# Filler matmuls on the tensor engine during the second recurrent scan and its routing

A Trainium2 kernel in raw Bass, reviewed for correctness before it was run.

## The reference

~~~python
import numpy as np
import jax
import jax.numpy as jnp
def _softmax(x, axis=-1):
    return jax.nn.softmax(x, axis=axis)
def _gelu(x):
    return jax.nn.gelu(x, approximate=True)
def _silu(x):
    return jax.nn.silu(x)
def _sigmoid(x):
    return jax.nn.sigmoid(x)
def _layernorm(x, axis=-1, eps=1e-05):
    m = jnp.mean(x, axis=axis, keepdims=True)
    v = jnp.var(x, axis=axis, keepdims=True)
    return (x - m) / jnp.sqrt(v + eps)
def _scatter_add(tgt, idx, src, axis=0):
    return tgt.at[idx].add(src)
def _segment_sum(src, seg, n):
    return jax.ops.segment_sum(src, seg, n)
kernel_name = 'mk_adaln_attn_ffn_d1_seqx_r8_cedd83'
def setup_inputs(seed: int=0):
    np.random.seed(seed)
    _w = jnp.asarray
    def _rec_inputs():
        import jax
        import jax.numpy as jnp
        _rk = jax.random.key(seed)
        x = -1.528e-05 + 0.9999 * jax.random.normal(jax.random.fold_in(_rk, 1), (32, 128, 128), jnp.float32)
        _lenS = 128 - jax.random.randint(jax.random.fold_in(_rk, 7), (32,), 0, max(1, 128 // 4) + 1, jnp.int32)
        _lenS2 = 128 - jax.random.randint(jax.random.fold_in(_rk, 8), (32,), 0, max(1, 128 // 4) + 1, jnp.int32)
        cond_1024 = -0.00608245 + 1.00131 * jax.random.normal(jax.random.fold_in(_rk, 11), (32, 128), jnp.float32)
        return (x, cond_1024)
    x, cond_1024 = _rec_inputs()
    def _L0_cond_setup():
        import jax, jax.numpy as jnp
        import numpy as np
        LATENT = 128
        key = jax.random.key(seed)
        k1, k2, k3, k4 = jax.random.split(key, 4)
        B, T, D = (64, 64, LATENT)
        h_t = jax.random.normal(k1, (B, D), dtype=jnp.float32)
        z = jax.random.normal(k2, (B, T, D), dtype=jnp.float32)
        bound = 1.0 / np.sqrt(2 * D)
        W = jax.random.uniform(k3, (D, 2 * D), minval=-bound, maxval=bound, dtype=jnp.float32)
        b = jax.random.uniform(k4, (D,), minval=-bound, maxval=bound, dtype=jnp.float32)
        alpha = jnp.full((D,), 0.1, dtype=jnp.float32)
        return {'h_t': h_t, 'z': z, 'W': W, 'b': b, 'alpha': alpha}
    _L0_cond_all = _L0_cond_setup()
    _L0_cond_in = {k: v for k, v in _L0_cond_all.items() if k in ('W', 'b', 'alpha')}
    del _L0_cond_all
    def _L0_attn_setup():
        import jax, jax.numpy as jnp
        import numpy as np
        NUM_HEADS = 16
        MAX_REL = 128
        def _rel_embeds(table, q_len, k_len):
            dist = jnp.arange(q_len)[:, None] - jnp.arange(k_len)[None, :]
            idx = jnp.clip(dist, -MAX_REL, MAX_REL) + MAX_REL
            return table[idx]
        key = jax.random.key(seed)
        ks = jax.random.split(key, 11)
        B, T, E = (4, 128, 128)
        D = E // NUM_HEADS
        P = 2 * MAX_REL + 1
        s = 0.02
        return {'hidden_states': jax.random.normal(ks[0], (B, T, E), jnp.float32), 'Wq': jax.random.normal(ks[1], (E, E), jnp.float32) * s, 'bq': jax.random.normal(ks[2], (E,), jnp.float32) * s, 'Wk': jax.random.normal(ks[3], (E, E), jnp.float32) * s, 'bk': jax.random.normal(ks[4], (E,), jnp.float32) * s, 'Wv': jax.random.normal(ks[5], (E, E), jnp.float32) * s, 'bv': jax.random.normal(ks[6], (E,), jnp.float32) * s, 'Wo': jax.random.normal(ks[7], (E, E), jnp.float32) * s, 'bo': jax.random.normal(ks[8], (E,), jnp.float32) * s, 'rel_k_emb': jax.random.normal(ks[9], (P, D), jnp.float32) * s, 'rel_v_emb': jax.random.normal(ks[10], (P, D), jnp.float32) * s}
    _L0_attn_all = _L0_attn_setup()
    _L0_attn_in = {k: v for k, v in _L0_attn_all.items() if k in ('Wq', 'bq', 'Wk', 'bk', 'Wv', 'bv', 'Wo', 'bo', 'rel_k_emb', 'rel_v_emb')}
    del _L0_attn_all
    def _L0_cond2_setup():
        import jax, jax.numpy as jnp
        import numpy as np
        N, T, D, H = (128, 64, 128, 128)
        key = jax.random.key(seed)
        k1, k2, k3, k4 = jax.random.split(key, 4)
        x = jax.random.normal(k1, (N, T, D), dtype=jnp.float32)
        h0 = jax.random.normal(k2, (N, H), dtype=jnp.float32)
        Wx = jax.random.normal(k3, (D, H), dtype=jnp.float32) / np.sqrt(D)
        Wh = jax.random.normal(k4, (H, H), dtype=jnp.float32) / np.sqrt(H)
        b = jnp.zeros((H,), dtype=jnp.float32)
        return {'x': x, 'h0': h0, 'Wx': Wx, 'Wh': Wh, 'b': b}
    _L0_cond2_all = _L0_cond2_setup()
    _L0_cond2_in = {k: v for k, v in _L0_cond2_all.items() if k in ('Wx', 'Wh', 'b')}
    del _L0_cond2_all
    def _L0_ffn_setup():
        import jax, jax.numpy as jnp
        import numpy as np
        TOP_K = 2
        key = jax.random.key(seed)
        ks = jax.random.split(key, 5)
        B, N, C, FF, E = (2, 256, 128, 512, 8)
        x = jax.random.normal(ks[0], (B, N, C), dtype=jnp.float32)
        router_w = jax.random.normal(ks[1], (E, C), dtype=jnp.float32) * 0.02
        lim1 = np.sqrt(6.0 / (FF + C))
        expert_w1 = jax.random.uniform(ks[2], (E, FF, C), dtype=jnp.float32, minval=-lim1, maxval=lim1)
        expert_b1 = jnp.zeros((E, FF), dtype=jnp.float32)
        expert_w2 = jax.random.uniform(ks[3], (E, C, FF), dtype=jnp.float32, minval=-lim1, maxval=lim1)
        expert_b2 = jnp.zeros((E, C), dtype=jnp.float32)
        return {'x': x, 'router_w': router_w, 'expert_w1': expert_w1, 'expert_b1': expert_b1, 'expert_w2': expert_w2, 'expert_b2': expert_b2}
    _L0_ffn_all = _L0_ffn_setup()
    _L0_ffn_in = {k: v for k, v in _L0_ffn_all.items() if k in ('router_w', 'expert_w1', 'expert_b1', 'expert_w2', 'expert_b2')}
    del _L0_ffn_all
    return {'x': x, 'cond_1024': cond_1024, 'L0_cond_W': _L0_cond_in['W'], 'L0_cond_b': _L0_cond_in['b'], 'L0_cond_alpha': _L0_cond_in['alpha'], 'L0_attn_Wq': _L0_attn_in['Wq'], 'L0_attn_bq': _L0_attn_in['bq'], 'L0_attn_Wk': _L0_attn_in['Wk'], 'L0_attn_bk': _L0_attn_in['bk'], 'L0_attn_Wv': _L0_attn_in['Wv'], 'L0_attn_bv': _L0_attn_in['bv'], 'L0_attn_Wo': _L0_attn_in['Wo'], 'L0_attn_bo': _L0_attn_in['bo'], 'L0_attn_rel_k_emb': _L0_attn_in['rel_k_emb'], 'L0_attn_rel_v_emb': _L0_attn_in['rel_v_emb'], 'L0_cond2_Wx': _L0_cond2_in['Wx'], 'L0_cond2_Wh': _L0_cond2_in['Wh'], 'L0_cond2_b': _L0_cond2_in['b'], 'L0_ffn_router_w': _L0_ffn_in['router_w'], 'L0_ffn_expert_w1': _L0_ffn_in['expert_w1'], 'L0_ffn_expert_b1': _L0_ffn_in['expert_b1'], 'L0_ffn_expert_w2': _L0_ffn_in['expert_w2'], 'L0_ffn_expert_b2': _L0_ffn_in['expert_b2']}
def reference(x, cond_1024, L0_cond_W, L0_cond_b, L0_cond_alpha, L0_attn_Wq, L0_attn_bq, L0_attn_Wk, L0_attn_bk, L0_attn_Wv, L0_attn_bv, L0_attn_Wo, L0_attn_bo, L0_attn_rel_k_emb, L0_attn_rel_v_emb, L0_cond2_Wx, L0_cond2_Wh, L0_cond2_b, L0_ffn_router_w, L0_ffn_expert_w1, L0_ffn_expert_b1, L0_ffn_expert_w2, L0_ffn_expert_b2):
    import jax
    import jax.numpy as jnp
    def _L0_cond_ref(h_t, z, W, b, alpha):
        import jax, jax.numpy as jnp
        import numpy as np
        LATENT = 128
        D = h_t.shape[-1]
        Wh = W[:, :D]
        Wz = W[:, D:]
        leak = 1.0 - alpha
        def step(h, z_t):
            gate = jax.nn.sigmoid(h @ Wh.T + z_t @ Wz.T + b)
            h_new = jnp.tanh(h * leak + gate * z_t)
            return (h_new, h_new)
        _, hs = jax.lax.scan(step, h_t, jnp.swapaxes(z, 0, 1))
        return jnp.swapaxes(hs, 0, 1)
    def _L0_attn_ref(hidden_states, Wq, bq, Wk, bk, Wv, bv, Wo, bo, rel_k_emb, rel_v_emb):
        import jax, jax.numpy as jnp
        import numpy as np
        NUM_HEADS = 16
        MAX_REL = 128
        def _rel_embeds(table, q_len, k_len):
            dist = jnp.arange(q_len)[:, None] - jnp.arange(k_len)[None, :]
            idx = jnp.clip(dist, -MAX_REL, MAX_REL) + MAX_REL
            return table[idx]
        B, T, E = hidden_states.shape
        H = NUM_HEADS
        D = E // H
        scaling = jnp.sqrt(jnp.asarray(D, hidden_states.dtype))
        q = hidden_states @ Wq.T + bq
        k = hidden_states @ Wk.T + bk
        v = hidden_states @ Wv.T + bv
        qh = q.reshape(B, T, H, D).transpose(0, 2, 1, 3)
        kh = k.reshape(B, T, H, D).transpose(0, 2, 1, 3)
        vh = v.reshape(B, T, H, D).transpose(0, 2, 1, 3)
        score1 = jnp.einsum('bhqd,bhkd->bhqk', qh, kh)
        rel_k = _rel_embeds(rel_k_emb, T, T)
        s2 = jnp.einsum('bhqd,qkd->qbhk', qh, rel_k)
        s2 = s2.reshape(T, H, B, T).transpose(2, 1, 0, 3)
        scores = (score1 + s2) / scaling
        attn = jax.nn.softmax(scores, axis=-1)
        w1 = jnp.einsum('bhqk,bhkd->bhqd', attn, vh)
        rel_v = _rel_embeds(rel_v_emb, T, T)
        se = attn.reshape(B * H, T, T).transpose(1, 0, 2)
        w2 = jnp.einsum('qnk,qkd->qnd', se, rel_v)
        w2 = w2.reshape(T, H, B, D).transpose(2, 1, 0, 3)
        out = (w1 + w2).transpose(0, 2, 1, 3).reshape(B, T, E)
        return out @ Wo.T + bo
    def _L0_cond2_ref(x, h0, Wx, Wh, b):
        import jax, jax.numpy as jnp
        import numpy as np
        N, T, D, H = (128, 64, 128, 128)
        xp = jnp.einsum('ntd,dh->nth', x, Wx) + b
        def step(prev_h, xp_t):
            next_h = jnp.tanh(xp_t + prev_h @ Wh)
            return (next_h, next_h)
        _, h = jax.lax.scan(step, h0, jnp.swapaxes(xp, 0, 1))
        return jnp.swapaxes(h, 0, 1)
    def _L0_ffn_ref(x, router_w, expert_w1, expert_b1, expert_w2, expert_b2):
        import jax, jax.numpy as jnp
        import numpy as np
        TOP_K = 2
        router_logits = jnp.einsum('bnc,ec->bne', x, router_w)
        router_probs = jax.nn.softmax(router_logits, axis=-1)
        expert_weights, expert_idx = jax.lax.top_k(router_probs, TOP_K)
        expert_weights = expert_weights / (expert_weights.sum(axis=-1, keepdims=True) + 1e-09)
        h = jnp.einsum('bnc,efc->bnef', x, expert_w1) + expert_b1
        h = jax.nn.gelu(h, approximate=False)
        out_all = jnp.einsum('bnef,ecf->bnec', h, expert_w2) + expert_b2
        out_k = jnp.take_along_axis(out_all, expert_idx[..., None], axis=2)
        return (out_k * expert_weights[..., None]).sum(axis=2)
    x = x + _L0_attn_ref(_L0_cond_ref(cond_1024, x, L0_cond_W, L0_cond_b, L0_cond_alpha), L0_attn_Wq, L0_attn_bq, L0_attn_Wk, L0_attn_bk, L0_attn_Wv, L0_attn_bv, L0_attn_Wo, L0_attn_bo, L0_attn_rel_k_emb, L0_attn_rel_v_emb)
    x = x + _L0_ffn_ref(_L0_cond2_ref(x, cond_1024, L0_cond2_Wx, L0_cond2_Wh, L0_cond2_b), L0_ffn_router_w, L0_ffn_expert_w1, L0_ffn_expert_b1, L0_ffn_expert_w2, L0_ffn_expert_b2)
    return x
_drawn_inputs = setup_inputs
def setup_inputs(seed=0):
    import zlib
    import numpy as np
    out = dict(_drawn_inputs(seed))
    spreads = {'L0_cond_alpha': (0.10000000149011612, 0.6),
     'L0_cond2_b': (0.0, 0.1),
     'L0_ffn_expert_b1': (0.0, 0.1),
     'L0_ffn_expert_b2': (0.0, 0.1)}
    factors = {'L0_cond_W': 5.983,
     'L0_cond_b': 22.788,
     'L0_attn_Wq': 8.0,
     'L0_attn_bq': 21.374,
     'L0_attn_Wk': 8.0,
     'L0_attn_bk': 64.0,
     'L0_attn_Wv': 3.492,
     'L0_attn_bv': 3.392,
     'L0_attn_Wo': 2.963,
     'L0_attn_rel_k_emb': 24.8,
     'L0_attn_rel_v_emb': 8.0}
    for name, (base, spread) in spreads.items():
        noise = np.random.default_rng([zlib.crc32(name.encode()), seed]).standard_normal(out[name].shape)
        drawn = base * np.exp(spread * noise) if base else spread * noise
        out[name] = jnp.asarray(drawn.astype(out[name].dtype))
    for name, factor in factors.items():
        out[name] = (out[name] * factor).astype(out[name].dtype)
    return out
~~~

## The kernel before

This version passed the check below.

Parts that the change does not touch are left out, as marked.

~~~python
from contextlib import ExitStack
import concourse.bass as bass
from concourse import mybir
F32 = mybir.dt.float32
U32 = mybir.dt.uint32
I32 = mybir.dt.int32
ALU = mybir.AluOpType
ACT = mybir.ActivationFunctionType
AX = mybir.AxisListType
P = 128
B = 32
T = 128
D = 128
H = 16
DH = D // H
QUAD = 4
NHG = H // QUAD
BANK = 512
E = 8
FF = 512
FC = FF // P
TC = BANK // B
NCH = T // TC
JT = BANK // P
GB = 4
NG = B // GB
N = B * T
NT = N // P
CAP = N + P
NS = 72
NULL = NS - 2 * N // P
MT = NT + 1
REL = 2 * T - 1
def build(nc, a):
    with ExitStack() as ctx:
        def sb(name, shape, dt=F32):
            return ctx.enter_context(nc.sbuf_tensor(name, shape, dt))
        def sem(name):
            return ctx.enter_context(nc.semaphore(name))
        s2_dram = nc.dram_tensor("s2_scratch", (H * B, T, T), F32).ap()
        ident = sb("ident", [P, P])
        q_all = sb("q_all", [P, B, T])
        wz, wh = sb("wz", [P, D]), sb("wh", [P, D])
        wq, wk, wv, wo = (sb(n, [P, D]) for n in ("wq", "wk", "wv", "wo"))
        wx2, wh2 = sb("wx2", [P, D]), sb("wh2", [P, D])
        cols = sb("cols", [P, 6])
        bv_bc = sb("bv_bc", [P, D])
        leak = sb("leak", [P, 1])
        hs = sb("hs", [P, T, B])
        xT = q_all[:].rearrange("p b t -> p (b t)").rearrange("p (t b) -> p t b", b=B)
        TOT = hs[:].rearrange("p t b -> p (t b)").rearrange("p (b h d) -> p b h d", h=H, d=DH)
        att = ctx.enter_context(ExitStack())
        def sba(name, shape, dt=F32):
            return att.enter_context(nc.sbuf_tensor(name, shape, dt))
        k_all = sba("k_all", [P, B, T])
        KB = [sba(f"KB{i}", [P, QUAD, QUAD, T]) for i in range(2)]
        V9 = sba("V9", [P, B, H, DH + 1])
        relv = sba("relv", [P, T, DH])
        scan = ctx.enter_context(ExitStack())
        def sbs(name, shape, dt=F32):
            return scan.enter_context(nc.sbuf_tensor(name, shape, dt))
        xT1 = sbs("xT1", [P, T, B])
        h0 = sbs("h0", [P, B])
        xz = [sbs(f"xz{i}", [P, TC, B, 2]) for i in range(2)]
        gl = sbs("gl", [P, B, 2])
        pre = sbs("pre", [P, B, 2])
        mask = sbs("mask", [P, QUAD])
        RK = sbs("RK", [P, REL])
        QD = [sbs(f"QD{i}", [P, QUAD, QUAD, B]) for i in range(3)]
        SETS = 4
        stage = [sbs(f"s2stage{i}", [P, NHG, QUAD, T]) for i in range(SETS)]
        banks = ctx.enter_context(nc.psum_tensor("banks", [P, 8 * BANK], F32))
        ps = [banks[:, i * BANK:(i + 1) * BANK] for i in range(8)]
        s_scan_in = sem("scan_inputs_loaded")
        s_x = [sem(f"inputs_loaded{i}") for i in range(2)]
        s_xz = [sem(f"paired_inputs_loaded{i}") for i in range(2)]
        s_att_in = sem("projection_inputs_loaded")
        s_late = sem("attention_weights_loaded")
        s_leak = sem("leak_ready")
        s_gpre = sem("gate_sums_ready")
        s_gate = sem("gate_ready")
        s_pre = sem("tanh_input_ready")
        s_h = sem("state_ready")
        s_qps = sem("query_sums_ready")
        s_kps = sem("key_sums_ready")
        s_qd = sem("query_blocks_ready")
        s_qf = sem("queries_copied")
        s_kf = sem("keys_copied")
        s_s2 = sem("relative_scores_ready")
        s_s2c = sem("relative_scores_copied")
        s_s2w = [sem(f"relative_scores_written{i}") for i in range(SETS)]
        s_vps = sem("value_sums_ready")
        s_vf = sem("values_copied")
        s2_out = s2_dram.rearrange("(g n) q k -> n g q k", g=NHG)
        VG = B // 4
        NQ = T // QUAD
        def state(t):
            return hs[:, t, :] if t >= 0 else h0[:]
        def relk_window(j, t):
            return RK[32 * j:32 * j + 32, T - 1 - t:2 * T - 1 - t]
        def quad(G):
            return slice(QUAD * G, QUAD * G + QUAD)
        with nc.Block() as block:
            @block.sync
            def _(sp):
                for dst, src in ((wz[:], a["wz"]), (wh[:], a["wh"]), (h0[:], a["condT"]), (cols[:], a["cols"])):
                    sp.dma_start(dst, src).then_inc(s_scan_in, 16)
                sp.dma_start(xT1[:, 0:TC, :], a["xT"][:, 0:TC, :]).then_inc(s_x[0], 16)
                sp.dma_start(xz[0][:], a["xz"][:, 0:TC]).then_inc(s_xz[0], 16)
                sp.dma_start(RK[:], a["rk"]).then_inc(s_att_in, 16)
                for dst, src in ((mask[:], a["mask"]), (wq[:], a["wq"]), (wk[:], a["wk"])):
                    sp.dma_start(dst, src).then_inc(s_att_in, 16)
                sp.dma_start(xT1[:, TC:, :], a["xT"][:, TC:, :]).then_inc(s_x[1], 16)
                sp.dma_start(xz[1][:], a["xz"][:, TC:2 * TC]).then_inc(s_xz[1], 16)
                win = bass.AP(a["relv"].tensor, 0, [[DH, P], [1, T * DH]])
                sp.dma_start(relv[:].rearrange("p q d -> p (q d)"), win).then_inc(s_late, 16)
                for dst, src in ((wv[:], a["wv"]), (wo[:], a["wo"]), (wx2[:], a["wx2"]), (wh2[:], a["wh2"]),
                                 (ident[:], a["ident"]), (bv_bc[:], a["bv"].partition_broadcast(P))):
                    sp.dma_start(dst, src).then_inc(s_late, 16)
                for G in range(NQ):
                    m = (G + 1) // QUAD
                    if (G + 1) % QUAD == 0 and 1 <= m < NCH - 1:
                        sp.wait_ge(s_pre, m * TC)
                        sp.dma_start(xz[(m + 1) % 2][:], a["xz"][:, (m + 1) * TC:(m + 2) * TC])\
                          .then_inc(s_xz[(m + 1) % 2], 16)
                    sp.wait_ge(s_s2c, 2 * G + 2)
                    sp.dma_start(s2_out[:, :, quad(G), :], stage[G % SETS][:]).then_inc(s_s2w[G % SETS], 16)
                for s in range(SETS):
                    sp.wait_ge(s_s2w[s], 16 * (NQ // SETS))
                sp.wait_ge(s_late, 16 * 7)
            @block.tensor
            def _(pe):
                pe.wait_ge(s_scan_in, 16 * 4)
                def project(w, bank, G):
                    return pe.matmul(ps[bank][:, 0:QUAD * B], w[:], hs[:, quad(G), :], start=True, stop=True)
                def input_sums(G):
                    if G == 0 or G == QUAD:
                        pe.wait_ge(s_x[G // QUAD], 16)
                    pe.matmul(ps[G % 2][:, 0:QUAD * B], wz[:], xT1[:, quad(G), :], start=True, stop=False,
                              skip_group_check=True)
                def query_sums(G):
                    if G == 0:
# ... lines 143 to 150 left out
                def scores(t):
# ... lines 152 to 156 left out
                    for j in range(QUAD):
                        mm = pe.matmul(ps[4 + j][:, tl * T:(tl + 1) * T],
                                       QD[G % 3][32 * j:32 * j + 32, tl].rearrange("p h b -> p (h b)"),
                                       relk_window(j, t), start=True, stop=True, tile_position=(32 * j, 0))
                    if tl == QUAD - 1:
                        mm.then_inc(s_s2, 1)
                input_sums(0)
                for t in range(T):
                    SG, k = t // QUAD, t % QUAD
                    G = SG - 2
                    if t:
                        pe.wait_ge(s_h, t)
                    pe.matmul(ps[SG % 2][:, k * B:(k + 1) * B], wh[:], state(t - 1), start=False, stop=True,
                              skip_group_check=True).then_inc(s_gpre, 1)
                    if k == 0 and SG >= 1:
                        query_sums(SG - 1)
# ... lines 173 to 192 left out
                for g in range(VG):
                    if g >= 2:
                        pe.wait_ge(s_vf, g - 1)
                    for j in range(4):
                        mm = pe.matmul(ps[g % 2][:, j * D:(j + 1) * D], hs[:, :, 4 * g + j], wv[:],
                                       start=True, stop=True)
                    mm.then_inc(s_vps, 1)
            @block.scalar
# ... lines 201 to 225 left out
            def _(dve):
# ... lines 227 to 246 left out
                for t in range(T):
                    SG, k = t // QUAD, t % QUAD
                    G = SG - 2
# ... lines 250 to 276 left out
        with ExitStack() as st4:
            def sb4(name, shape, dt=F32):
                return st4.enter_context(nc.sbuf_tensor(name, shape, dt))
            HH = H // 2
            UG = 2 * GB
            NU = NG * UG
            RING = 4
            LEAD = 3
            PAIRS = B // 2
            QL = 32
            QJ = T // QL
            JOBS = 4
            QPJ = QL // JOBS
            GBH = GB * H
            PT = [sb4(f"PT{i}", [P, GBH // 2, T // 2, 2, 2]) for i in range(2)]
# ... lines 292 to 331 left out
            with nc.Block() as block:
# ... lines 333 to 386 left out
                def _(pe):
                    def content_scores(U):
# ... lines 389 to 394 left out
                        for j in range(2 * half, 2 * half + 2):
                            mm = pe.matmul(ps[j][:], q_all[32 * j:32 * j + 32, b, :],
                                           KB[g % 2][32 * j:32 * j + 32, :, b % GB, :], start=True, stop=True,
                                           tile_position=(32 * j, 0))
                        mm.then_inc(s_s1, 1)
                    def turn_scores(U):
                        pe.wait_ge(s_sub, U + 1)
                        for x in range(2):
# ... lines 403 to 405 left out
                            for j in range(4):
                                mm = pe.transpose(blocked[:, j // 2, j % 2], sc[U % RING][:, 4 * x + j, :], ident[:])
                            mm.then_inc(s_tr, 1)
                    def value_product(b):
                        S = 2 * b + 2
# ... lines 411 to 415 left out
                        for h in range(H):
                            i, j = h // QJ, h % QJ
                            bh = b % GB * H + h
                            mm = pe.matmul(ps[6][32 * j:32 * j + DH + 1, i * T:(i + 1) * T], V9[:, b, h, :],
                                           PT[b // GB % 2][:, bh // 2, :, bh % 2, :], start=True, stop=True,
                                           tile_position=(0, 32 * j))
                        mm.then_inc(s_w1, 1)
                    def relative_product(g, k, bank):
                        for ql in range(k * QPJ, (k + 1) * QPJ):
                            for j in range(QJ):
                                q = QL * j + ql
                                mm = pe.matmul(ps[bank][32 * j:32 * j + DH, ql % QPJ * GBH:(ql % QPJ + 1) * GBH],
                                               relv[:, T - 1 - q, :], PT[g % 2][:, :, q // 2, :, q % 2],
                                               start=True, stop=True, tile_position=(0, 32 * j))
                        mm.then_inc(s_w2, 1)
                    def turn_values(b):
# ... lines 432 to 434 left out
                        for i in range(4):
                            mm = pe.transpose(ps[7][:, i * T:(i + 1) * T], w1e[:, i * T:(i + 1) * T], ident[:])
                        mm.then_inc(s_w1t, 1)
                    for U in range(LEAD):
# ... lines 439 to 535 left out
                        if g >= 1 and s % 2:
                            copy_relative(g - 1, s // 2, 6, s_e6)
                    for k in range(JOBS):
                        copy_relative(NG - 1, k, k, s_e2)
        att.close()
        x1r = sb("x1r", [P, NT, D])
        with ExitStack() as st5:
            OT = st5.enter_context(nc.sbuf_tensor("OT", [P, B, T], F32))
            s_tt = sem("attention_outputs_turned")
            s_ot = sem("attention_outputs_copied")
            s_y = sem("output_projection_ready")
            s_x1 = sem("residual_ready")
            s_x1t = sem("residual_transposed")
            s_x1r = sem("residual_rows_ready")
            with nc.Block() as block:
                @block.scalar
                def _(act):
                    for c in range(NCH):
                        act.wait_ge(s_tt, c + 1)
                        act.activation(OT[:, 4 * c:4 * c + 4, :], ps[c % 4][:].rearrange("p (b t) -> p b t", t=T),
                                       ACT.Copy).then_inc(s_ot, 1)
                    for c in range(NCH):
                        act.wait_ge(s_x1t, c + 1)
                        act.activation(x1r[:, c * JT:(c + 1) * JT, :], ps[c][:].rearrange("p (j d) -> p j d", d=D),
                                       ACT.Copy).then_inc(s_x1r, 1)
                @block.tensor
                def _(pe):
                    for c in range(NCH + 1):
                        if c < NCH:
                            if c >= 4:
                                pe.wait_ge(s_ot, c - 3)
                            for j in range(4):
                                mm = pe.transpose(ps[c % 4][:, j * T:(j + 1) * T],
                                                  TOT[:, 4 * c + j].rearrange("p h d -> p (h d)"), ident[:])
                            mm.then_inc(s_tt, 1)
                        if c >= 1:
                            n = c - 1
                            pe.wait_ge(s_ot, n + 1)
                            if n >= 4:
                                pe.wait_ge(s_x1, n - 3)
                            pe.matmul(ps[4 + n % 4][:], wo[:], OT[:, 4 * n:4 * n + 4, :].rearrange("p b t -> p (b t)"),
                                      start=True, stop=True).then_inc(s_y, 1)
                    pe.wait_ge(s_x1, NCH)
                    for n in range(NCH):
                        x1 = xT[:, n * TC:(n + 1) * TC, :].rearrange("p t b -> p (t b)")
                        for j in range(JT):
                            mm = pe.transpose(ps[n][:, j * P:(j + 1) * P], x1[:, j * P:(j + 1) * P], ident[:])
                        mm.then_inc(s_x1t, 1)
                @block.vector
                def _(dve):
                    for c in range(NCH):
                        at = xT[:, :, 4 * c:4 * c + 4].rearrange("p t b -> p b t")
                        dve.wait_ge(s_y, c + 1)
                        dve.scalar_tensor_tensor(out=at, in0=ps[4 + c % 4][:].rearrange("p (b t) -> p b t", t=T),
                                                 scalar=cols[:, 4:5], in1=at,
                                                 op0=ALU.add, op1=ALU.add).then_inc(s_x1, 1)
        xg_dram = nc.dram_tensor("expert_inputs", (E * CAP + NULL * P, D + 1), F32).ap()
        yg_dram = nc.dram_tensor("expert_outputs", (2 * N + (E + NULL) * P, D), F32).ap()
        h2 = [sb(f"h2_{i}", [P, TC, B]) for i in range(2)]
        w1a = sb("w1a", [P, E, FF + FC])
        w2all = sb("w2all", [P, E, FC * D + D])
        rwT = sb("rwT", [P, E])
        upper = sb("upper", [P, P])
        ones = sb("ones", [P, P])
        iota = sb("iota", [P, E])
        ebase = sb("ebase", [P, E])
        mult = sb("mult", [P, MT])
        tri = sb("tri", [P, E, E])
        tiles = sb("tiles", [P, NS])
        padid = sb("padid", [P, E + NULL])
        destf = sb("destf", [P, 2 * JT])
        pad = sb("pad", [P, E + NULL, D + 1])
        wts = sb("wts", [P, 2, NT])
        tab = sb("tab", [P, 2, NS], I32)
        tabf = sb("tabf", [P, 2, NS])
        ends = sb("ends", [P, E], I32)
        cnt = sb("cnt", [P, E])
        ge = sb("ge", [P, NS, E])
        gm = sb("gm", [P, NS, E])
        gt = sb("gt", [P, E, MT])
        nt = sb("nt", [P, E])
        nte = sb("nte", [P, E, E])
        cum = sb("cum", [P, E])
        adj = sb("adj", [P, E])
        rows = [sb(f"rows{i}", [P, 2 * JT, D + 1]) for i in range(2)]
        slotu = [sb(f"slotu{i}", [P, 2 * JT], U32) for i in range(2)]
        top = sb("top", [P, JT, 8])
        topi = sb("topi", [P, JT, 8], U32)
        topf = sb("topf", [P, JT, 8])
        lg = sb("lg", [P, JT, E])
        lgc = sb("lgc", [P, JT, E])
        ex = sb("ex", [P, JT, E])
        small = sb("small", [P, 4, JT])
        sel = sb("sel", [P, 2, JT, E])
        both = sb("both", [P, JT, E])
        exs = sb("exs", [P, 2, JT, E])
        er = sb("er", [P, 2, JT])
        pos = sb("pos", [P, JT, E])
        offs = sb("offs", [P, JT + 1, E])
        slotf = sb("slotf", [P, 2, JT])
        s_c2 = sem("scan2_state_loaded")
        s_rin = sem("router_inputs_loaded")
        s_win = sem("expert_weights_loaded")
        s_r = sem("scan2_sums_ready")
        s_h2 = sem("scan2_state_ready")
        s_pad = sem("padding_rows_ready")
        s_null = sem("unused_tiles_written")
        s_lg = sem("logits_ready")
        s_rt = sem("state_rows_ready")
        s_v = sem("routing_chain")
        s_ea = sem("router_shift_ready")
        s_eb = sem("router_exp_ready")
        s_sel = sem("choices_ready")
        s_pos = sem("positions_ready")
        s_slot = sem("rows_and_slots_ready")
        s_sc = sem("rows_scattered")
        s_scd = sem("chunk_scattered")
        s_slotf = sem("slot_numbers_ready")
        s_init = sem("routing_start_values_set")
        s_tab = sem("tile_table_ready")
        s_end = sem("expert_ends_ready")
        s_spass2 = sem("sync_ends_wait_passed")
        s_fill = sem("padding_scattered")
        s_rpass = sem("gpsimd_routing_wait_passed")
        VLINKS = 18
        def before(r, j):
            return h2[r][:, j - 1, :] if j else h2[1 - r][:, TC - 1, :]
        def steps2(eng, step):
            step(0, 0, True, False)
            step(0, 1, True, True)
            with eng.Fori(1, NCH // 2) as i:
                for r in range(2):
                    step(i, r, True, True)
            step(NCH // 2, 0, False, True)
        with nc.Block() as block:
            @block.sync
            def _(sp):
                sp.dma_start(h2[1][:, TC - 1, :], a["condT"]).then_inc(s_c2, 16)
                for dst, src in ((rwT[:], a["rwT"]), (upper[:], a["upper"]),
                                 (iota[:], a["iota"].partition_broadcast(P)),
                                 (ebase[:], a["ebase"].partition_broadcast(P)),
                                 (mult[:], a["mult"].partition_broadcast(P)),
                                 (tri[:].rearrange("p a b -> p (a b)"), a["tri"].partition_broadcast(P)),
                                 (tiles[:], a["tiles"].partition_broadcast(P)),
                                 (padid[:], a["padid"]), (destf[:], a["dest"])):
                    sp.dma_start(dst, src).then_inc(s_rin, 16)
                sp.dma_start(w1a[:, :, 0:FF], a["w1T"]).then_inc(s_win, 16)
                sp.dma_start(w1a[:, :, FF:], a["b1c"]).then_inc(s_win, 16)
                sp.dma_start(w2all[:, :, 0:FC * D], a["w2T"].rearrange("p e f d -> p e (f d)")).then_inc(s_win, 16)
                for e in range(E):
                    sp.dma_start(w2all[:, e, FC * D:], a["b2"][e].partition_broadcast(P)).then_inc(s_win, 16)
                sp.wait_ge(s_pad, 1)
                sp.dma_start(xg_dram[E * CAP:, :].rearrange("(n p) w -> p n w", p=P), pad[:, E:, :]).then_inc(s_null, 16)
                sp.wait_ge(s_null, 16)
                sp.wait_ge(s_win, 16 * (3 + E))
                sp.wait_ge(s_end, 1)
                sp.sem_inc(s_spass2, 1)
                for e in range(E):
                    end = sp.value_load(ends[0:1, e:e + 1], min_val=0, max_val=E * CAP - P)
                    sp.dma_start(xg_dram[bass.ds(end, P), :], pad[:, e, :]).then_inc(s_fill, 16)
                sp.wait_ge(s_fill, 16 * E)
            @block.tensor
            def _(pe):
                pe.wait_ge(s_c2, 16)
                def step(i, r, scan_on, route_on):
                    m = i * 2 + r
                    o = 1 - r
                    if not scan_on:
                        pe.wait_ge(s_h2, T + 1)
                    if isinstance(m, int) and m == 1:
                        pe.wait_ge(s_rin, 144)
                        pe.wait_ge(s_init, 1)
                    for j in range(TC):
                        if scan_on:
                            t = m * TC + j
                            pe.matmul(ps[j % 2][:, 0:B], wx2[:], xT[:, bass.ds(t, 1), :], start=True, stop=False)
                            pe.wait_ge(s_h2, t + 1)
                            pe.matmul(ps[j % 2][:, 0:B], wh2[:], before(r, j), start=False, stop=True)\
                              .then_inc(s_r, 1)
                        if not route_on:
                            continue
                        c = m - 1
                        if 2 <= j < 2 + JT:
                            k = j - 2
                            if k == 0:
                                pe.wait_ge(s_slot, c + 1)
                            tile = h2[o][:].rearrange("p t b -> p (t b)")[:, k * P:(k + 1) * P]
                            mm = pe.matmul(ps[2][:, k * E:(k + 1) * E], tile, rwT[:], start=True, stop=True)
                            if k == JT - 1:
                                mm.then_inc(s_lg, 1)
                            mm = pe.transpose(ps[3][:, k * P:(k + 1) * P], tile, ident[:])
                            if k == JT - 1:
                                mm.then_inc(s_rt, 1)
                        if j == 10:
                            pe.wait_ge(s_sel, c + 1)
                            chosen = both[:].rearrange("p j e -> p (j e)")
                            pe.matmul(ps[4][:, 0:JT * E], upper[:], chosen, start=True, stop=True)
                            pe.matmul(ps[4][:, JT * E:2 * JT * E], ones[:], chosen, start=True, stop=True)\
                              .then_inc(s_pos, 1)
                steps2(pe, step)
            @block.scalar
            def _(act):
                act.sem_inc(s_h2, 1)
                act.preload_act_table_set("exp_and_others")
                act.wait_ge(s_c2, 16)
                def step(i, r, scan_on, route_on):
                    m = i * 2 + r
                    for j in range(TC):
                        if scan_on:
                            t = m * TC + j
                            act.wait_ge(s_r, t + 1)
                            act.activation(h2[r][:, j, :], ps[j % 2][:, 0:B], ACT.Tanh,
                                           bias=cols[:, 5:6]).then_inc(s_h2, 1)
                        if route_on and j == 9:
                            act.wait_ge(s_ea, m)
                            act.activation(ex[:], lg[:], ACT.Exp).then_inc(s_eb, 1)
                steps2(act, step)
            @block.gpsimd
            def _(pool):
                pool.sem_inc(s_scd, 2)
                pool.wait_ge(s_rin, 144)
                pool.memset(ones[:], 1.0)
                pool.memset(pad[:, :, 0:D], 0.0)
                pool.tensor_copy(pad[:, :, D].bitcast(U32), padid[:]).then_inc(s_pad, 1)
                def step(i, r, scan_on, route_on):
                    if not route_on:
                        return
                    m = i * 2 + r
                    c = m - 1
                    o = 1 - r
                    pool.wait_ge(s_slot, c + 2)
                    pool.sem_inc(s_rpass, 1)
                    for k in range(2 * JT):
                        pool.indirect_dma_start(xg_dram, bass.IndirectOffsetOnAxis(slotu[o][:, k:k + 1], 0),
                                                rows[o][:, k, :], None).then_inc(s_sc, 16)
                    pool.wait_ge(s_sc, (c + 1) * (16 * 2 * JT))
                    pool.sem_inc(s_scd, 1)
                steps2(pool, step)
            @block.vector
            def _(dve):
                dve.sem_inc(s_slot, 1)
                dve.wait_ge(s_rin, 144)
                dve.wait_ge(s_pad, 1)
                dve.tensor_copy(offs[:, 0, :], ebase[:]).then_inc(s_init, 1)
                dve.wait_ge(s_init, 1)
                def step(i, r, scan_on, route_on):
                    if not route_on:
                        return
                    m = i * 2 + r
                    c = m - 1
                    o = 1 - r
                    k = [0]
                    def link(op):
                        k[0] += 1
                        op.then_inc(s_v, 1)
                        dve.wait_ge(s_v, c * VLINKS + k[0])
                    def over_e(v):
                        return v.unsqueeze(len(v.shape)).broadcast_to([*v.shape, E])
                    dve.wait_ge(s_lg, c + 1)
                    link(dve.tensor_copy(lgc[:], ps[2][:, 0:JT * E].rearrange("p (j e) -> p j e", e=E)))
                    dve.tensor_reduce(small[:, 0, :], lgc[:], AX.X, ALU.max)
                    for j in range(JT):
                        op = dve.max(top[:, j, :], lgc[:, j, :])
                    link(op)
                    dve.tensor_tensor(lg[:], lgc[:], over_e(small[:, 0, :]), ALU.subtract).then_inc(s_ea, 1)
                    for j in range(JT):
                        op = dve.max_index(topi[:, j, :], top[:, j, :], lgc[:, j, :])
                    link(op)
                    link(dve.tensor_copy(topf[:], topi[:]))
                    for x in range(2):
                        op = dve.tensor_tensor(sel[:, x], iota[:].unsqueeze(1).broadcast_to([P, JT, E]),
                                               topf[:, :, x:x + 1].broadcast_to([P, JT, E]), ALU.is_equal)
                    link(op)
                    dve.tensor_tensor(both[:], sel[:, 0], sel[:, 1], ALU.add).then_inc(s_sel, 1)
                    dve.wait_ge(s_rt, c + 1)
                    dve.wait_ge(s_scd, c + 1)
                    for x in range(2):
                        dve.tensor_copy(rows[o][:, x * JT:(x + 1) * JT, 0:D], ps[3][:].rearrange("p (j d) -> p j d", d=D))
                    link(dve.tensor_copy(rows[o][:, :, D].bitcast(U32), destf[:]))
                    link(dve.tensor_scalar(destf[:], destf[:], float(BANK), None, ALU.add))
                    dve.wait_ge(s_eb, c + 1)
                    dve.tensor_reduce(small[:, 0, :], ex[:], AX.X, ALU.add)
                    link(dve.tensor_tensor(exs[:], sel[:], ex[:].unsqueeze(1).broadcast_to([P, 2, JT, E]), ALU.mult))
                    link(dve.tensor_reduce(er[:], exs[:], AX.X, ALU.add))
                    link(dve.tensor_tensor(small[:, 1, :], er[:, 0], er[:, 1], ALU.add))
                    link(dve.scalar_tensor_tensor(out=small[:, 2, :], in0=small[:, 0, :], scalar=1e-9,
                                                  in1=small[:, 1, :], op0=ALU.mult, op1=ALU.add))
                    link(dve.reciprocal(small[:, 3, :], small[:, 2, :]))
                    dve.tensor_tensor(wts[:, :, bass.ds(c * JT, JT)], er[:],
                                      small[:, 3, :].unsqueeze(1).broadcast_to([P, 2, JT]), ALU.mult)
                    dve.wait_ge(s_pos, c + 1)
                    totals = ps[4][:, JT * E:2 * JT * E].rearrange("p (j e) -> p j e", e=E)
                    for j in range(JT):
                        link(dve.tensor_tensor(offs[:, j + 1, :], offs[:, j, :], totals[:, j, :], ALU.add))
                    link(dve.tensor_tensor(pos[:], ps[4][:, 0:JT * E].rearrange("p (j e) -> p j e", e=E),
                                           offs[:, 0:JT, :], ALU.add))
                    dve.tensor_copy(offs[:, 0, :], offs[:, JT, :])
                    link(dve.tensor_tensor(exs[:], sel[:], pos[:].unsqueeze(1).broadcast_to([P, 2, JT, E]), ALU.mult))
                    assert k[0] == VLINKS, k
                    dve.tensor_reduce(slotf[:], exs[:], AX.X, ALU.add).then_inc(s_slotf, 1)
                    dve.wait_ge(s_slotf, c + 1)
                    dve.tensor_copy(slotu[o][:], slotf[:].rearrange("p x j -> p (x j)")).then_inc(s_slot, 1)
# ... lines 838 to 861 left out
        RX = 8
# ... lines 863 to 881 left out
        def over_tiles(eng, step):
            for k in range(RX):
                step(0, k, k, True, True)
            with eng.Fori(1, NS // RX - 1) as i:
                for k in range(RX):
                    step(i, k, i * RX + k, True, True)
            for k in range(RX):
                i = NS // RX - 1
                step(i, k, i * RX + k, k < RX - 1, k < RX - 2)
        with nc.Block() as block:
            @block.sync
            def _(sp):
# ... lines 894 to 901 left out
                with sp.Fori(1, NS // RX) as i:
                    for k in range(RX):
                        load(i, k, True)
            @block.tensor
            def _(pe):
                pe.sem_inc(s_up, 2)
                pe.sem_inc(s_dn, 2)
                def turn(i, k, s):
                    pe.wait_ge(s_xr[k % RX], i * 16 + 16)
                    pe.wait_ge(s_xt, s + 1)
                    pe.transpose(ps[k % 2][:, 0:P], xr[k % RX][:, 0:D], ident[:]).then_inc(s_tx, 1)
                def up(k, s):
                    pe.wait_ge(s_xt, s + 3)
                    pe.wait_ge(s_w1, s + 1)
                    pe.wait_ge(s_hid, s + 1)
                    for f in range(FC):
                        mm = pe.matmul(ps[2 + k % 2][:, f * P:(f + 1) * P], w1b[k % 2][:, f * P:(f + 1) * P], xt[k % 2][:],
                                       start=True, stop=True)
                    mm.then_inc(s_up, 1)
                turn(0, 0, 0)
# ... lines 922 to 972 left out
            def _(dve):
# ... lines 974 to 988 left out
                def step(i, k, s, has_next, has_second):
# ... lines 990 to 993 left out
                    dve.wait_ge(s_dn, s + 3)
                    if not (isinstance(i, int) and i == 0):
                        dve.wait_ge(s_ys[k], i * 16)
                    dve.wait_ge(s_w2r, s + 1)
                    dve.tensor_tensor(yr[k][:], ps[4 + k % 2][:, 0:D], w2b[k % 2][:, FC * D:], ALU.add).then_inc(s_yr, 1)
                over_tiles(dve, step)
        RY = 4
# ... lines 1001 to 1005 left out
        with nc.Block() as block:
# ... lines 1007 to 1018 left out
            def _(dve):
                dve.sem_inc(s_o1, RY)
                with dve.Fori(0, NCH // RY) as i:
                    for k in range(RY):
                        c = i * RY + k
                        dve.wait_ge(s_yb[k], i * 32 + 32)
                        for x in range(2):
                            for j in range(JT):
                                row = x1r[:, bass.ds(c * JT + j, 1), :]
                                op = dve.scalar_tensor_tensor(out=row, in0=yb[k][:, x, j, :].unsqueeze(1),
                                                              scalar=wts[:, x, bass.ds(c * JT + j, 1)], in1=row,
# ... lines 1030 to 1036 left out
            def _(act):
                with act.Fori(0, NCH // 2) as i:
                    for r in range(2):
# ... lines 1040 to 1042 left out
                        act.dma_start(a["out"].rearrange("(c j p) d -> c p j d", j=JT, p=P)[bass.ds(c, 1)]
                                      .rearrange("c p j d -> (c p) j d"), x1r[:, bass.ds(c * JT, JT), :])\
                           .then_inc(s_out[r], 16)
                for r in range(2):
                    act.wait_ge(s_out[r], 16 * (NCH // 2))
def kernel(x, cond_1024, L0_cond_W, L0_cond_b, L0_cond_alpha, L0_attn_Wq, L0_attn_bq, L0_attn_Wk, L0_attn_bk,
# ... lines 1049 to 1057 left out
    arrays = {
# ... lines 1059 to 1068 left out
        "mask": np.tile(np.eye(QUAD, dtype=np.float32), (P // QUAD, 1)),
        "relv": f(L0_attn_rel_v_emb)[REL:0:-1],
        "ident": np.eye(P, dtype=np.float32),
        "w1T": f(L0_ffn_expert_w1).transpose(2, 0, 1),
        "w2T": f(L0_ffn_expert_w2).reshape(E, D, FC, P).transpose(3, 0, 2, 1),
# ... lines 1074 to 1088 left out
    a = {n: nc.dram_tensor(f"in_{n}", v.shape, mybir.dt.from_np(v.dtype), kind="ExternalInput").ap()
         for n, v in arrays.items()}
    a["out"] = nc.dram_tensor("out_rows", (T * B, D), F32, kind="ExternalOutput").ap()
# ... lines 1092 to 1095 left out
~~~

## The change

The second scan issues small matmuls separated by waits on the scalar engine's tanh, so the tensor engine idles for much of each step and its clock can fall to half rate. The change issues a 128x128x512 bf16 matmul in the gap between the input product and the recurrent product. Its operands are bf16 views of the resident `ident` and of the first two row tiles of `x1r`, and its result goes to PSUM bank 7, which this block does not otherwise use. Steps that come right after routing matmuls skip the filler.

~~~diff
--- before.py
+++ after.py
@@ -1,8 +1,9 @@
 from contextlib import ExitStack
 import concourse.bass as bass
 from concourse import mybir
 F32 = mybir.dt.float32
+BF16 = mybir.dt.bfloat16
 U32 = mybir.dt.uint32
 I32 = mybir.dt.int32
 ALU = mybir.AluOpType
 ACT = mybir.ActivationFunctionType
@@ -657,8 +658,9 @@
         s_spass2 = sem("sync_ends_wait_passed")
         s_fill = sem("padding_scattered")
         s_rpass = sem("gpsimd_routing_wait_passed")
         VLINKS = 18
+        busy = x1r[:, 0:2, :].rearrange("p n d -> p (n d)").bitcast(BF16)
         def before(r, j):
             return h2[r][:, j - 1, :] if j else h2[1 - r][:, TC - 1, :]
         def steps2(eng, step):
             step(0, 0, True, False)
@@ -696,8 +698,10 @@
                 sp.wait_ge(s_fill, 16 * E)
             @block.tensor
             def _(pe):
                 pe.wait_ge(s_c2, 16)
+                def keep_busy():
+                    pe.matmul(ps[7][:], ident[:].bitcast(BF16)[:, 0:P], busy, start=True, stop=True)
                 def step(i, r, scan_on, route_on):
                     m = i * 2 + r
                     o = 1 - r
                     if not scan_on:
@@ -708,8 +712,10 @@
                     for j in range(TC):
                         if scan_on:
                             t = m * TC + j
                             pe.matmul(ps[j % 2][:, 0:B], wx2[:], xT[:, bass.ds(t, 1), :], start=True, stop=False)
+                            if not route_on or not (3 <= j < 3 + JT or j == 11):
+                                keep_busy()
                             pe.wait_ge(s_h2, t + 1)
                             pe.matmul(ps[j % 2][:, 0:B], wh2[:], before(r, j), start=False, stop=True)\
                               .then_inc(s_r, 1)
                         if not route_on:
~~~

## The check

The check is the build for the chip, then a run in the instruction-level simulator with its race detector on. The run must end, and the outputs must be finite and agree with the reference within bounds. The ways it can end:

A. it passes
B. a data race: two accesses to the same memory (SBUF, PSUM or DRAM) that nothing orders, a PSUM bank conflict among them
C. a semaphore race: a wait that different increments can meet, or an increment or clear that is not ordered with a wait and can change what the wait sees
D. deadlock or hang: instructions wait on each other for ever, whether the build finds the cycle, the simulator stops, or the run times out
E. NaN or inf turns up in an output or on the way
F. wrong values: finite, but they differ from the reference by more than the check allows
G. a read of memory that was never written or still holds another tile's data, or an access out of bounds
H. the build refuses the kernel: no space, an operand or instruction that the hardware rules do not allow, or a check of the builder such as low-precision accumulation
I. the chip stops the program with an error

## The review, before the run

**Operands and shapes.** `ident[:].bitcast(BF16)[:, 0:P]` is [128,128] bf16. `busy` is 2*128 fp32 words, so 512 bf16 per partition. The output `ps[7][:]` is 512 fp32, exactly one 2 KiB bank. Both inputs are bf16 and the output is fp32, so the operand rules hold. The remaining build risk is whether `bitcast` rescales the last dimension. Other visible uses only go from F32 to U32, but these views are contiguous.

**Bank 7.** The last reader before this block is the scalar engine's copy for c = 7 in the preceding block. The block boundary separates the two. The earlier version already depends on that boundary: `ps[0]` is rewritten here after a scalar read whose `s_x1r` increment nobody waits on. Inside this block only the tensor engine touches bank 7, in program order, and no engine reads it. The scan uses banks 0 and 1, and routing uses 2, 3 and 4.

**Accumulation groups.** The filler sits between `start=True, stop=False` and `start=False, stop=True` on `ps[j % 2]`. Its own `start=True` clears written-bits in bank 7 only, as the Trainium skill's page "PSUM — Partial Sum Buffer" describes. The partial sum in bank 0 or 1 survives.

**Ordering of inputs.** `x1r[:, 0:2, :]` is written by the c = 0 activation of the preceding block, and the next visible write is in the final block. `ident` is loaded in the first block under `s_late`. Both are only read here, so there is no race.

**Semaphores.** The filler neither waits nor increments. Counts on `s_r` and `s_h2` stay at one per step, and `s_lg`, `s_rt` and `s_pos` at one per chunk. The filler precedes `pe.wait_ge(s_h2, t + 1)` and blocks on nothing, so no new deadlock exists. The condition `not (3 <= j < 3 + JT or j == 11)` only selects steps. `route_on` is a Python boolean, also inside `Fori`.

**Numerics of the views: the place of least trust.** `ident` is harmless. Word 1.0 is 0x3F800000, so its halves are 0.0 and 1.0 in bf16. `busy` is different. It reinterprets real fp32 residual values rather than converting them.

The high half of each word is a truncated value and is finite. The low half is sixteen low mantissa bits read as sign, exponent and fraction. When bits 14..7 are all ones, that half is a bf16 inf or NaN. For near-random mantissas this happens once in 256.

`busy` covers 128*256 = 32768 words, so about 128 low halves are non-finite, nearly all of them NaN. The source is a normal draw plus an fp32 projection, passed through fp32 transposes and a copy, so the low bits are populated.

The identity does not confine them, because 0 * NaN is NaN. A NaN at one partition poisons the whole output column over all 128 output partitions. An even column contains at least one with probability 1 - (255/256)^128, about 39%. Roughly 100 of the 512 columns of bank 7 become NaN at the very first filler, m = 0, j = 0.

Nothing consumes bank 7 in this block, and a later `start=True` matmul would overwrite it, so the final output should stay finite and correct. The outcome depends on whether the simulator objects to non-finite values in an instruction's operands or result. A strict simulator stops at that first filler. A check of the outputs alone would let it through. No line in the kernel masks or converts these halves.

**Wrong values.** The filler writes no consumed buffer, so the arithmetic of the scan and routing is unchanged.

Chances: A 0.27, B 0.03, C 0.01, D 0.01, E 0.59, F 0.01, G 0.02, H 0.05, I 0.01.

Forecast: E

## The result

The version produced NaN or inf.

~~~text
NonfiniteError: x1r has 137 nan elements, 0.20904541015625%
~~~

## The repair

A later version passed the same check. Against the failing version:

~~~diff
--- before.py
+++ after.py
@@ -628,18 +628,20 @@
         ex = sb("ex", [P, JT, E])
         small = sb("small", [P, 4, JT])
         sel = sb("sel", [P, 2, JT, E])
         both = sb("both", [P, JT, E])
         exs = sb("exs", [P, 2, JT, E])
         er = sb("er", [P, 2, JT])
         pos = sb("pos", [P, JT, E])
         offs = sb("offs", [P, JT + 1, E])
         slotf = sb("slotf", [P, 2, JT])
+        unread = sb("unread", [P, BANK], BF16)
+        s_un = sem("unread_operand_set")
         s_c2 = sem("scan2_state_loaded")
         s_rin = sem("router_inputs_loaded")
         s_win = sem("expert_weights_loaded")
         s_r = sem("scan2_sums_ready")
         s_h2 = sem("scan2_state_ready")
         s_pad = sem("padding_rows_ready")
         s_null = sem("unused_tiles_written")
         s_lg = sem("logits_ready")
         s_rt = sem("state_rows_ready")
@@ -653,19 +655,18 @@
         s_scd = sem("chunk_scattered")
         s_slotf = sem("slot_numbers_ready")
         s_init = sem("routing_start_values_set")
         s_tab = sem("tile_table_ready")
         s_end = sem("expert_ends_ready")
         s_spass2 = sem("sync_ends_wait_passed")
         s_fill = sem("padding_scattered")
         s_rpass = sem("gpsimd_routing_wait_passed")
         VLINKS = 18
-        busy = x1r[:, 0:2, :].rearrange("p n d -> p (n d)").bitcast(BF16)
         def before(r, j):
             return h2[r][:, j - 1, :] if j else h2[1 - r][:, TC - 1, :]
         def steps2(eng, step):
             step(0, 0, True, False)
             step(0, 1, True, True)
             with eng.Fori(1, NCH // 2) as i:
                 for r in range(2):
                     step(i, r, True, True)
             step(NCH // 2, 0, False, True)
@@ -693,20 +694,21 @@
                 sp.wait_ge(s_end, 1)
                 sp.sem_inc(s_spass2, 1)
                 for e in range(E):
                     end = sp.value_load(ends[0:1, e:e + 1], min_val=0, max_val=E * CAP - P)
                     sp.dma_start(xg_dram[bass.ds(end, P), :], pad[:, e, :]).then_inc(s_fill, 16)
                 sp.wait_ge(s_fill, 16 * E)
             @block.tensor
             def _(pe):
                 pe.wait_ge(s_c2, 16)
+                pe.wait_ge(s_un, 1)
                 def keep_busy():
-                    pe.matmul(ps[7][:], ident[:].bitcast(BF16)[:, 0:P], busy, start=True, stop=True)
+                    pe.matmul(ps[7][:], unread[:, 0:P], unread[:], start=True, stop=True)
                 def step(i, r, scan_on, route_on):
                     m = i * 2 + r
                     o = 1 - r
                     if not scan_on:
                         pe.wait_ge(s_h2, T + 1)
                     if isinstance(m, int) and m == 1:
                         pe.wait_ge(s_rin, 144)
                         pe.wait_ge(s_init, 1)
                     for j in range(TC):
@@ -773,18 +775,19 @@
                     pool.sem_inc(s_rpass, 1)
                     for k in range(2 * JT):
                         pool.indirect_dma_start(xg_dram, bass.IndirectOffsetOnAxis(slotu[o][:, k:k + 1], 0),
                                                 rows[o][:, k, :], None).then_inc(s_sc, 16)
                     pool.wait_ge(s_sc, (c + 1) * (16 * 2 * JT))
                     pool.sem_inc(s_scd, 1)
                 steps2(pool, step)
             @block.vector
             def _(dve):
+                dve.memset(unread[:], 1.0).then_inc(s_un, 1)
                 dve.sem_inc(s_slot, 1)
                 dve.wait_ge(s_rin, 144)
                 dve.wait_ge(s_pad, 1)
                 dve.tensor_copy(offs[:, 0, :], ebase[:]).then_inc(s_init, 1)
                 dve.wait_ge(s_init, 1)
                 def step(i, r, scan_on, route_on):
                     if not route_on:
                         return
                     m = i * 2 + r
~~~

## Which parts matter

Each of these was run through the same check:

- only the part of the repair at lines 637 to 637 (from `s_c2 = sem("scan2_state_loaded")`) of the failing version: produced NaN or inf, as before
- the repair without its part at lines 662 to 662 (from `busy = x1r[:, 0:2, :].rearrange("p n d -> p (n d)").bitcast(BF16)`) of the failing version: passed the check
- the repair without its part at lines 782 to 782 (from `dve.sem_inc(s_slot, 1)`) of the failing version: deadlocked ("DeadlockException: Deadlock detected! / simulate(): machine quiescent with 64 timeline(s) still parked — deadlock: /   core 0 I-7266: parked on SemWait { wait: SyncWait { sync_type: semaphore, id: 178, ant_name: Some("expert_ends_ready"), wait_mode: sem_ge_imm, wait_value: Some(1), wait_reg: None }, receive_overhead_ns: 0 }")

## Why

**The fault.** The change builds the moving operand from live data: `busy = x1r[:, 0:2, :].rearrange("p n d -> p (n d)").bitcast(BF16)`. `bitcast` does not convert a value. It cuts every fp32 word into two 16-bit halves and names each half a bf16. `keep_busy()` then passes that view to `pe.matmul(ps[7][:], ident[:].bitcast(BF16)[:, 0:P], busy, start=True, stop=True)`.

**Why some halves are NaN.** The high half holds the sign, exponent and top seven fraction bits of the value, so it is finite for a finite residual. The low half holds sixteen mantissa bits. Read as bf16, it is inf or NaN whenever its bits 14..7 are all ones, about one time in 256 for random bits. The view has 128 * 256 = 32768 low halves, so about 128 should be non-finite. About one of those would be an infinity and the rest NaN.

**How this meets the message.** The tool reports `x1r has 137 nan elements, 0.20904541015625%`. The fraction 137 / 65536 is exactly 0.20904541015625%, and 65536 = 128 * 512 is the element count of the bf16 view. The whole of `x1r` as fp32 has 128 * 32 * 128 = 524288 elements, which would give about 0.026%. A chunk of four fp32 tiles, as the scalar engine's copy writes it, also has 65536 elements, but that access is unchanged from the version that passed. So the tool counted the reinterpreted operand, and the residual itself is not shown to be bad. The name `x1r` also shows that it objected to an input of the matmul and not to bank 7.

In code order the first filler is in `step(0, 0, True, False)` at j = 0, right after the first `wx2` product. The message names no instruction, so that place rests on the code.

**What removes it.** The working line is the new filler, `pe.matmul(ps[7][:], unread[:, 0:P], unread[:], start=True, stop=True)`. It reads a true bf16 tensor filled by `dve.memset(unread[:], 1.0).then_inc(s_un, 1)`. Every operand is 1.0 and every product sum is 128. `pe.wait_ge(s_un, 1)` orders the read after the fill.

**What the runs of parts decide.**
- Declaring `unread` and `s_un` alone still produced NaN or inf, since the filler still read `busy`.
- Keeping the `busy` line passed the check. Defining the view is harmless; reading it is the fault.
- Leaving out the memset deadlocked. `pe.wait_ge(s_un, 1)` stands ahead of every matmul of the block, and the memset was the only increment of `s_un`. With no scan sums and no logits, the other engines stay at their waits. The printed timeline, on `expert_ends_ready`, fits `sp.wait_ge(s_end, 1)`, which is one of the 64 parked and not the root.

This is a cure and not a silencing: the filler no longer reads non-finite values. The output arithmetic was not at stake, since no line shown in this block reads bank 7.

**Not settled.** No run replaced only the moving operand. By arithmetic the `ident` view holds only 0.0 and 1.0, so keeping it should also pass; not run. Leaving out `pe.wait_ge(s_un, 1)` alone was not run either. No run shows whether the filler makes the kernel faster.

## On a chip

Probably only the checker objects. In the code shown the filler's NaN sums stay in bank 7, which nothing in this block reads, and the Trainium skill's page "PSUM — Partial Sum Buffer" says a matmul that opens a group overwrites its output instead of adding to it. Nothing shown says that the chip faults on a NaN operand, and no chip run is shown.

## The review in hindsight

The review was right, and the step that decided it was reading `bitcast(BF16)` as a cut of the word: "When bits 14..7 are all ones, that half is a bf16 inf or NaN." From that it estimated about 128 non-finite halves in 32768 words, nearly all NaN; the tool counted 137. It also separated the `ident` view, whose halves are only 0.0 and 1.0, from the `busy` view.

It left open whether the simulator would object to an operand or a result that nothing reads, and gave passing 0.27 for that reason. The message answers this for an operand: the tool named `x1r`. Whether a non-finite result alone would stop it is not shown. The paragraph on columns poisoned through 0 * NaN was sound but was not needed for the failure. The code contained no real flaw in the steps marked safe that any run exposed.

## What to carry to other kernels

When a change reinterprets resident fp32 data as a narrower float, look at both halves of the word: the low half is raw mantissa bits, and about one in 256 random halves is a bf16 inf or NaN. This check stopped at a matmul operand with NaN in it although no line shown in the block reads the result, so dummy work needs finite inputs too. Give filler instructions a buffer of their own, fill it with a constant, and make the reader wait on the fill. When adding that wait, make sure the increment is there, since the run without the memset deadlocked.
